# A change to a kernel

A Trainium2 kernel in Tile. Each change is traced through the code before it is run; then its result is given, and at the end why.

## The inputs

From the reference program:

~~~python
kernel_name = 'mk_flamingo_gated_d4_seqx_r8_c29ca9'
~~~

The reference program's inputs, by name, type and shape:

~~~text
x: float32 [16, 56, 256]
ctx_512: float32 [16, 1500, 64]
g_xattn: float32 [4]
g_ffn: float32 [4]
L0_xattn_Wq: float32 [256, 256]
L0_xattn_Wkv_expand: float32 [512, 64]
L0_xattn_Wout: float32 [256, 256]
L0_ffn_Wg: float32 [16, 256]
L0_ffn_W1: float32 [16, 176, 256]
L0_ffn_W2: float32 [16, 256, 176]
L0_ffn_W3: float32 [16, 176, 256]
L0_ffn_W1s: float32 [352, 256]
L0_ffn_W2s: float32 [256, 352]
L0_ffn_W3s: float32 [352, 256]
L1_xattn_Wq: float32 [2048, 256]
L1_xattn_w_kc_q: float32 [16, 128, 192]
L1_xattn_w_kc_kv: float32 [16, 128, 64]
L1_xattn_W_qr: float32 [16, 192, 64]
L1_xattn_W_kr: float32 [16, 64, 64]
L1_xattn_Wo: float32 [256, 2048]
L1_ffn_weight: float8_e4m3fn [256, 256]
L1_ffn_weight_scale: float32 []
L1_ffn_input_scale: bfloat16 []
L2_xattn_Wq: float32 [2048, 256]
L2_xattn_w_kc_q: float32 [16, 128, 192]
L2_xattn_w_kc_kv: float32 [16, 128, 64]
L2_xattn_W_qr: float32 [16, 192, 64]
L2_xattn_W_kr: float32 [16, 64, 64]
L2_xattn_Wo: float32 [256, 2048]
L2_ffn_router_w: float32 [256, 8]
L2_ffn_gate_w: float32 [8, 256, 512]
L2_ffn_up_w: float32 [8, 256, 512]
L2_ffn_down_w: float32 [8, 512, 256]
L3_xattn_Wq: float32 [2048, 256]
L3_xattn_w_kc_q: float32 [16, 128, 192]
L3_xattn_w_kc_kv: float32 [16, 128, 64]
L3_xattn_W_qr: float32 [16, 192, 64]
L3_xattn_W_kr: float32 [16, 64, 64]
L3_xattn_Wo: float32 [256, 2048]
L3_ffn_router_w: float32 [16, 256]
L3_ffn_expert_bias: float32 [16]
L3_ffn_gate_proj: float32 [16, 256, 224]
L3_ffn_up_proj: float32 [16, 256, 224]
L3_ffn_down_proj: float32 [16, 224, 256]
~~~

## The kernel

This version passes the check below. Parts that the changes do not touch are left out, as marked.

~~~python
from contextlib import ExitStack, contextmanager
import numpy as np
import concourse.bass as bass
import concourse.tile as tile
from concourse import mybir
from concourse._compat import with_exitstack
from concourse.masks import make_identity
F32 = mybir.dt.float32
BF16 = mybir.dt.bfloat16
I32 = mybir.dt.int32
U8 = mybir.dt.uint8
AF = mybir.ActivationFunctionType
ALU = mybir.AluOpType
AX = mybir.AxisListType
PSUM = bass.MemoryType.PSUM
B, S, D = 16, 56, 256
L, DC = 1500, 64
H = 16
TP = 2 * S
NT = B // 2
KP, KC = 125, 12
DQ = 192
QT = 128
# ... lines 24 to 36 left out
def flamingo_kernel(ctx: ExitStack, tc: tile.TileContext, d: dict, out: bass.AP):
# ... lines 38 to 40 left out
    const = ctx.enter_context(tc.tile_pool(name="const", bufs=1))
    wpool = ctx.enter_context(tc.tile_pool(name="wpool", bufs=2))
    stat = ctx.enter_context(tc.tile_pool(name="stat", bufs=2))
    psm = ctx.enter_context(tc.tile_pool(name="psm", bufs=2, space=PSUM))
    in_order = tc.keep_in_program_order
    def misc():
        return psm.tile([128, 512], F32, tag="m", name="m_ps")
# ... lines 48 to 56 left out
    ident = const.tile([128, 128], F32, name="ident")
# ... lines 58 to 61 left out
    xnT = const.tile([128, 2, NT, TP], F32, name="xnT")
# ... lines 63 to 66 left out
    def occupy(n, ps=None):
        ps = misc() if ps is None else ps
        for _ in range(n):
# ... lines 70 to 74 left out
    def inverse_root(pool, var, n=1):
        v = pool.tile([TP, 2, n], F32, name="v")
        half = pool.tile([TP, n], I32, name="halfbits")
        y = pool.tile([TP, n], F32, name="y")
        in_order(nc.vector.tensor_scalar(v[:, 0], var, EPS, None, ALU.add))
        in_order(nc.vector.tensor_scalar(half, v[:, 0].bitcast(I32), 1, None, ALU.logical_shift_right))
        in_order(nc.vector.tensor_scalar(y.bitcast(I32), half, -1.0, float(0x5F3759DF), ALU.mult, ALU.add))
        in_order(nc.vector.tensor_scalar(v[:, 0], v[:, 0], -0.5, None, ALU.mult))
        for i in range(3):
            if n == 1:
                in_order(nc.vector.tensor_scalar(v[:, 1], y, y, v[:, 0], ALU.mult, ALU.mult))
            else:
                in_order(nc.vector.tensor_tensor(v[:, 1], y, y, ALU.mult))
                in_order(nc.vector.tensor_tensor(v[:, 1], v[:, 1], v[:, 0], ALU.mult))
            in_order(nc.vector.scalar_tensor_tensor(y, v[:, 1], 1.5, y, ALU.add, ALU.mult))
            if i == 0:
                yield
                yield
                yield
        return y
    def inverse_root_now(pool, var, n):
        root = inverse_root(pool, var, n)
# ... lines 97 to 101 left out
    class Normed:
        def __init__(self, pool):
            self.pool, self.kept = pool, {}
        def stats(self, t):
            if t % 2 == 0:
                self.st = self.pool.tile([TP, 2, 6], F32, name="nst", bufs=4)
                self.mv = self.pool.tile([TP, 2, 2], F32, name="nmv", bufs=4)
            in_order(nc.vector.bn_stats(self.st[:, t % 2, :], x[:, t, :]))
            in_order(nc.vector.bn_aggr(self.mv[:, t % 2, :], self.st[:, t % 2, :]))
        def root(self, t):
            rstd = self.pool.tile([TP, 2], F32, name="nrstd", bufs=4)
            in_order(nc.vector.tensor_scalar(rstd, self.mv[:, :, 1], EPS, None, ALU.add))
            in_order(nc.scalar.activation(rstd, rstd, AF.Sqrt))
            self.kept[t] = self.mv, rstd
        def apply(self, t):
            mv, rstd = self.kept.pop(t)
            self.xn = self.pool.tile([TP, 2, D], F32, name="nxn")
            in_order(nc.vector.reciprocal(rstd, rstd))
            for u in range(2):
                in_order(nc.vector.tensor_scalar(
                    self.xn[:, u, :], x[:, t + u, :], mv[:, u, 0:1], rstd[:, u : u + 1], ALU.subtract, ALU.mult
                ))
        def turn(self, t, o=None):
            ps = misc()[:, 0 : 4 * TP].rearrange("p (k u c) -> p k u c", k=2, u=2)
            for u in range(2):
                for k in range(2):
                    in_order(nc.tensor.transpose(ps[:, k, u, :], self.xn[:, u, k * 128 : (k + 1) * 128], ident[0:TP, 0:TP]))
            in_order(nc.scalar.copy(xnT[:, :, t : t + 2, :] if o is None else o, ps))
    class Next:
        def __init__(self, l):
            self.l, self.whole, self.stack = l, ExitStack(), ExitStack()
            g = self.whole.enter_context(tc.tile_pool(name=f"g{l}", bufs=1, side="right", reuse_waits="tile"))
            self.G = g.tile([128, H // 2, D], F32, name="G")
            self.pool = self.stack.enter_context(tc.tile_pool(name=f"q{l}", bufs=2, side="right", reuse_waits="tile"))
            self.normed = Normed(self.pool)
            self.made = {}
        def absorb(self, *gs, idle=None):
            todo = [absorbing(self.l, g, self.G, self.pool, self.made, in_order) for g in gs]
            while todo:
                todo = [a for a in todo if next(a, self) is not self]
                if todo and idle is not None:
                    occupy(2, idle)
        def tile(self, t):
            n = self.normed
            n.stats(t)
            if t % 2 == 0 and t > 0:
                n.apply(t - 2)
                n.turn(t - 2)
            if t % 2 == 1:
                n.root(t - 1)
            if t == NT - 1:
                n.apply(t - 1)
                n.turn(t - 1)
# ... lines 155 to 169 left out
    def absorbing(l, g, G, pool, made, pin):
# ... lines 171 to 173 left out
        bufs = {1: 8, 2: 5, 3: 8}[l]
# ... lines 175 to 222 left out
        ps = misc()
        for j in range(2):
            pin(nc.tensor.matmul(ps[64 * j : 64 * j + 64, 0:D], wkv[:, j, :], wo[:, j, :], start=True, stop=True))
        pin(nc.scalar.copy(G[:, g, :], ps[:, 0:D]))
    def spread(qT, ps, g, half, engines=(0, 1, 1, 0), pin=lambda i: i):
        pv = ps.rearrange("p (t b s) -> p t b s", t=4, b=2)
        for a in range(2):
            qv = qT[:, 4 * half : 4 * half + 4, :].rearrange("p t (a s h) -> p t a h s", a=2, s=S)[:, :, a, g, :]
            for b in range(2):
                o, i = qv[64 * b : 64 * b + 64], pv[64 * a : 64 * a + 64, :, b, :]
                pin((nc.vector.tensor_copy, nc.scalar.copy)[engines[2 * a + b]](o, i))
    def queries(l, qT, G, pp, made):
        with ExitStack() as st:
            p1 = st.enter_context(tc.tile_pool(name=f"q{l}c", bufs=1, reuse_waits="tile"))
            ps_q = st.enter_context(tc.tile_pool(name=f"q{l}p", bufs=2, space=PSUM, reuse_waits="tile"))
            xT = xnT.rearrange("p k t c -> p k (t c)")
            if l == 2:
                cq = p1.tile([128, 2, S], F32, name="cq")
                sq = p1.tile([128, 2, S], F32, name="sq")
# ... lines 242 to 245 left out
            def project(g, half, M, later=False, engines=(0, 1, 1, 0)):
                pin = in_order if later else (lambda i: i)
                ps = misc()[:, 0 : 4 * TP] if later else ps_q.tile([128, 4 * TP], F32, name="q_ps")
# ... lines 249 to 251 left out
            def project_roped(g, half, M):
                rs = []
                for c in range(3):
# ... lines 255 to 264 left out
                    nc.gpsimd.tensor_tensor(r, r, o, ALU.add)
                    rs.append(r.rearrange("p n s -> p (n s)"))
# ... lines 267 to 281 left out
            for g, half in order:
                if g + 1 >= n and half == (0 if g >= n or l != 2 else 1) and g + 1 < H // 2:
                    for _ in absorbing(l, g + 1, G, pp, made, lambda i: i):
                        pass
# ... lines 286 to 296 left out
    def attention_mha(router, roping):
        with ExitStack() as st:
            ap1 = st.enter_context(tc.tile_pool(name="a0c", bufs=1))
            ap = st.enter_context(tc.tile_pool(name="a0", bufs=2))
            ps_s = st.enter_context(tc.tile_pool(name="a0s", bufs=1, space=PSUM))
            ps_t = st.enter_context(tc.tile_pool(name="a0t", bufs=2, space=PSUM))
            ps_k = st.enter_context(tc.tile_pool(name="a0k", bufs=1, space=PSUM))
# ... lines 304 to 309 left out
            k0 = ap1.tile([TP, NT, DC], F32, name="k0")
# ... lines 311 to 325 left out
            xn = ap1.tile([TP, 4, D], F32, name="xn")
# ... lines 327 to 331 left out
            in_order(nc.gpsimd.tensor_copy(identb, ident))
# ... lines 333 to 337 left out
            router.load_weights()
# ... lines 339 to 342 left out
            for _ in range(6):
                next(clear)
            for half in range(2):
                ps = turns()
                for i in range(4):
                    in_order(nc.tensor.transpose(ps[0:DC, i * TP : (i + 1) * TP], k0[:, 4 * half + i, :], ident[0:TP, 0:TP]))
                o = k0d[:, 8 * half : 8 * half + 8]
                i = bcast(ps[0:DC, 0 : 4 * TP].rearrange("p (n s) -> p n s", s=S), 2, 2)
                in_order(nc.scalar.copy(o, i))
            def keys(t):
# ... lines 353 to 355 left out
                for h in range(4):
                    i = ps[32 * h : 32 * h + 32].rearrange("p q (b s) -> p q b s", b=2)
                    in_order(nc.scalar.copy(kb[32 * h : 32 * h + 32, :, :, h, :], i))
# ... lines 359 to 369 left out
            def norm(half):
                mv = stat.tile([TP, 4, 2], F32, name="mv4")
                st = stat.tile([TP, 4, 6], F32, name="st4")
                for i in range(4):
                    in_order(nc.vector.bn_stats(st[:, i, :], x[:, 4 * half + i, :]))
                    in_order(nc.vector.bn_aggr(mv[:, i, :], st[:, i, :]))
                rstd = inverse_root_now(stat, mv[:, :, 1], 4)
                for i in range(4):
                    in_order(nc.vector.tensor_scalar(
                        xn[:, i, :], x[:, 4 * half + i, :], mv[:, i, 0:1], rstd[:, i : i + 1], ALU.subtract, ALU.mult
                    ))
            def turn_normed(half):
                for k in range(2):
                    ps = (turns, misc)[k]()
                    for i in range(4):
                        in_order(nc.tensor.transpose(ps[:, i * TP : (i + 1) * TP], xn[:, i, k * 128 : (k + 1) * 128], ident[0:TP, 0:TP]))
                    copy = nc.vector.tensor_copy if k == 0 else nc.scalar.copy
                    in_order(copy(xnT[:, k, 4 * half : 4 * half + 4, :].rearrange("p t c -> p (t c)"), ps[:, 0 : 4 * TP]))
            def queries(half):
                for q in range(4):
                    ps = (turns, misc)[q % 2]()[:, 0 : 4 * TP]
                    for k in range(2):
                        in_order(nc.tensor.matmul(
                            ps,
                            wq[:, k, q * 128 : (q + 1) * 128],
                            xnT[:, k, 4 * half : 4 * half + 4, :].rearrange("p t c -> p (t c)"),
# ... lines 396 to 399 left out
            class Pair:
                def __init__(self, t):
                    self.t = t
                def scores(self):
                    t = self.t
                    self.s = []
                    for u in range(2):
# ... lines 407 to 421 left out
                        self.s.append(s[:, 0:448].rearrange("p (h s) -> p h s", s=S))
                def shift(self):
                    self.mx = ap.tile([128, 2, 8], F32, name="mx")
                    self.p = ap.tile([128, 2, 8, S], F32, name="p0")
                    for u in range(2):
                        in_order(nc.vector.tensor_reduce(self.mx[:, u], self.s[u], AX.X, ALU.max))
                        in_order(nc.vector.tensor_tensor(self.p[:, u], self.s[u], bcast(self.mx[:, u], 2, S), ALU.subtract))
                def exps(self):
                    in_order(nc.scalar.activation(self.p, self.p, AF.Exp))
                def turned(self):
                    self.pT = ap.tile([TP, H // 2, 128], F32, name="pT0")
                    for u in range(2):
                        ps = turns()[0:TP, :].rearrange("p (g q) -> p g q", g=4)
                        for g in range(4):
                            in_order(nc.tensor.transpose(ps[:, g, :], self.p[:, u, 2 * g : 2 * g + 2, :].rearrange("p h s -> p (h s)"), ident))
                        copy = nc.scalar.copy if u == 0 else nc.vector.tensor_copy
                        in_order(copy(self.pT[:, 4 * u : 4 * u + 4, :], ps))
                def values(self):
                    self.c = misc()
# ... lines 441 to 451 left out
                def turn_context(self):
                    ps = misc()
                    for k in range(2):
                        in_order(nc.tensor.transpose(ps[:, 128 * k : 128 * k + 128], self.ctx[:, 4 * k : 4 * k + 4].rearrange("p g a c -> p (g a c)"), ident))
                    self.ctxT = ap.tile([128, 2, 2, S], F32, name="ctxT0")
                    in_order(nc.scalar.copy(self.ctxT, ps[:, 0:256].rearrange("p (k b s) -> p k b s", k=2, b=2)[:, :, :, 0:S]))
                def project(self):
                    self.o = misc()[0:TP, 0:D]
                    for k in range(2):
                        in_order(nc.tensor.matmul(self.o, self.ctxT[:, k].rearrange("p b s -> p (b s)"), wo[:, k, :], start=k == 0, stop=k == 1))
                def add(self):
                    in_order(nc.vector.scalar_tensor_tensor(
                        x[:, self.t, :], self.o, gates[0:TP, 0:1], x[:, self.t, :], ALU.mult, ALU.add
                    ))
            batches = [router.token_tiles(t, 2) for t in range(0, NT, 2)]
            def route(i, phase):
                k = i - 4 - "abc".index(phase)
                if k >= 0 and k % 2 == 0 and k // 2 < len(batches):
                    next(batches[k // 2])
            pairs = [Pair(t) for t in range(NT)]
            def at(i):
                return pairs[i] if 0 <= i < NT else None
# ... lines 474 to 480 left out
            for i in range(NT + 2):
                new, turn, last = at(i), at(i - 1), at(i - 2)
                if turn:
                    turn.turned()
                if last:
                    last.turn_context()
# ... lines 487 to 495 left out
                if turn:
                    turn.values()
                if last:
                    last.project()
                if turn:
                    turn.normalize()
                if last:
                    last.add()
# ... lines 504 to 506 left out
                if i + 1 < NT:
                    keys(i + 1)
                    pairs[i + 1].vb = make_values(i + 1)
                route(i, "c")
                route(i, "a")
                route(i, "b")
                route(i, "a")
                route(i, "b")
                if i < 4:
                    roping.rope(i)
                    roping.load(i + 2, nc.sync)
                    for _ in range(5):
                        next(clear, None)
                if i == 4:
# ... lines 521 to 527 stand in the diff
            def keys_again(t):
                kvTs[t] = kp.tile([128, L], F32, name="kvT")
                in_order(nc.sync.dma_start(kvTs[t], turned_kv[t]))
            ap1 = st.enter_context(tc.tile_pool(name=f"a{l}c", bufs=1, reuse_waits="tile"))
            qT = ap1.tile([128, NT, 8 * TP], F32, name="qT")
            G = nxt.G
            kvTs = {}
            kp = st.enter_context(tc.tile_pool(name=f"k{l}", bufs=2, reuse_waits="tile"))
            if l > 1:
                keys_again(0)
            left = queries(l, qT, G, nxt.pool, nxt.made)
            if not left:
                nxt.stack.close()
            for g in range(2 if l < 3 else 0):
                load_absorbed(l + 1, g)
            ap = st.enter_context(tc.tile_pool(name=f"a{l}", bufs=2, reuse_waits="tile"))
            dram_rd = st.enter_context(tc.tile_pool(name=f"a{l}d", bufs=3, space=bass.MemoryType.DRAM))
            ps_s = st.enter_context(tc.tile_pool(name=f"a{l}s", bufs=1, space=PSUM, reuse_waits="tile"))
# ... lines 546 to 551 left out
            nq = 8 * TP // QT
            def keys(t, z):
# ... lines 554 to 559 left out
                ps = misc()
                for c in range(4):
                    in_order(nc.tensor.transpose(
                        ps[:, c * KP : (c + 1) * KP], kv[:, t, 4 * z + c].rearrange("p b e -> p (b e)"), ident[0:KP, 0:KP]
                    ))
                in_order(nc.scalar.copy(kvTs[t][:, z * 4 * KP : (z + 1) * 4 * KP], ps[:, 0 : 4 * KP]))
                if z == 2:
                    in_order(nc.sync.dma_start(turned_kv[t], kvTs[t]))
            class Step:
                def __init__(self, t, j):
                    self.t, self.j = t, j
                def scores(self, z):
                    t, j = self.t, self.j
                    for b, o in enumerate((sp0[z], sp1[:, z, :])):
# ... lines 574 to 604 left out
                def invert(self):
# ... lines 606 to 610 left out
                    in_order(nc.gpsimd.tensor_tensor(d[:, 0:1], d[:, 0:1], d[:, 1:2], ALU.add))
                    in_order(nc.gpsimd.tensor_tensor(d[:, 2:3], d[:, 2:3], d[:, 0:1], ALU.add))
# ... lines 613 to 618 left out
                def turned(self, n):
# ... lines 620 to 622 left out
                    ps = sp0[n - 1] if 1 <= n <= 3 else misc()
                    ps = ps[0:KP, :].rearrange("p (c q) -> p c q", c=4)
                    for c in range(4):
                        k = (4 * z + c) * KP
                        in_order(nc.tensor.transpose(ps[:, c, :], self.p[b][:, k : k + KP], ident))
# ... lines 628 to 630 left out
                    else:
                        in_order(nc.scalar.copy(o, ps))
                def values(self):
                    self.pv = misc()[:, 0:QT]
# ... lines 635 to 639 left out
                def keep(self):
# ... lines 641 to 644 left out
                                cols = slice(lo - self.j * QT, hi - self.j * QT)
                                in_order(nc.vector.tensor_tensor(
                                    ctxs[self.t][64 * a : 64 * a + 64, b, lo - 448 * a : hi - 448 * a],
                                    self.pv[64 * b : 64 * b + 64, cols],
                                    self.rep[64 * b : 64 * b + 64, cols],
                                    ALU.mult,
                                ))
            def project(t):
                ctxT = ctxs.pop(t)
                ps = misc()
                for h in range(H // 2):
                    in_order(nc.tensor.matmul(ps[0:TP, 0:D], ctxT.rearrange("p b (s h) -> p h (b s)", s=S)[:, h, :], G[:, h, :], start=h == 0, stop=h == H // 2 - 1))
                yield
                in_order(nc.vector.scalar_tensor_tensor(x[:, t, :], ps[0:TP, 0:D], gates[0:TP, l : l + 1], x[:, t, :], ALU.mult, ALU.add))
# ... lines 659 to 664 stand in the diff
                return steps[i] if 0 <= i < n else None
            for z in range(3 if l == 1 else 0):
                keys(0, z)
            after = iter(())
            for k in range(n + 2):
                new, turn, val = at(k), at(k - 1), at(k - 2)
                if new:
                    if new.j == 0:
                        ctxs[new.t] = ap.tile([128, 2, H // 2 * S], F32, name="ctxT")
                    for z in range(3):
                        new.scores(z)
                        new.maxima0(z)
                    if new.t + 1 < NT and new.j in (2, 3, 4):
                        keys(new.t + 1, new.j - 2)
                next(after, None)
# ... lines 680 to 682 left out
                next(after, None)
                next(after, None)
                if val:
                    val.values()
                    val.keep()
                for i in range(6):
                    if new and i == 2:
                        new.exps1()
                        new.invert()
                    if turn:
                        turn.turned(i)
                if k == 0:
                    if left:
                        left.pop(0)(engines=(0, 0, 0, 0))
                        left.pop(0)(engines=(0, 0, 0, 0))
# ... lines 698 to 713 stand in the diff
            self.cos = pool.tile([KP, KC, DC], F32, name="cos")
            self.sin = pool.tile([KP, KC, DC], F32, name="sin")
        def load(self, t, queue, pool=None):
            if t == 0:
                in_order(queue.dma_start(self.cos, d["cos_k"]))
                in_order(queue.dma_start(self.sin, d["sin_k"]))
            self.raw[t] = (pool or self.pool).tile([KP, 2, KC, DC], F32, name="raw", bufs=2)
            in_order(queue.dma_start(self.raw[t], d["ctx"][2 * t : 2 * t + 2].rearrange("b (p c) e -> p b c e", c=KC)))
        def parts(self, t):
            hd = DC // 2
            raw = self.raw.pop(t)
            o = kv[:, t].rearrange("p c b e -> p b c e")
            in_order(nc.gpsimd.tensor_tensor(o, raw, bcast(self.cos, 1, 2), ALU.mult))
            yield
            for h in range(2):
# ... lines 729 to 731 left out
                in_order(nc.gpsimd.tensor_tensor(o[:, :, :, mine], o[:, :, :, mine], rot, ALU.add))
                yield
        def rope(self, t):
            for _ in self.parts(t):
                pass
        def rest(self, st):
            late = st.enter_context(tc.tile_pool(name="rope2", bufs=1, reuse_waits="tile"))
            for t in range(6, NT):
                self.load(t, nc.sync, late)
            for t in range(4, NT):
                yield from self.parts(t)
    class Router:
        def __init__(self, l, keep, temporary):
            self.l, self.keep, self.temporary = l, keep, temporary
            self.pool = temporary.enter_context(tc.tile_pool(name=f"r{l}", bufs=1))
            self.n_e, _, _, self.top, self.n_t, self.n_sure = MOE[l]
            self.wr = keep.tile([128, 2, self.n_e], F32, name="wr")
            self.weight = keep.tile([TP, NT, self.top], F32, name="weight")
            if l == 3:
                self.bias = keep.tile([TP, self.n_e], F32, name="bias")
# ... lines 752 to 757 left out
        def token_tile(self, t):
            l, n_e, top, pool = self.l, self.n_e, self.top, self.pool
            st = pool.tile([TP, 6], F32, name="st")
            mv = pool.tile([TP, 2], F32, name="mv")
            in_order(nc.vector.bn_stats(st, x[:, t, :]))
            in_order(nc.vector.bn_aggr(mv, st))
            rstd = yield from inverse_root(pool, mv[:, 1:2])
            xr = pool.tile([TP, top, DX], F32, name="xr")
            in_order(nc.vector.tensor_scalar(xr[:, 0, 0:D], x[:, t, :], mv[:, 0:1], rstd, ALU.subtract, ALU.mult))
# ... lines 767 to 769 left out
            for j in range(1, top):
                copy = nc.gpsimd.tensor_copy if j == 3 else nc.scalar.copy
                in_order(copy(xr[:, j, 0:D], xr[:, 0, 0:D]))
            ps = misc()
            for k in range(2):
                in_order(nc.tensor.transpose(ps[:, k * TP : (k + 1) * TP], xr[:, 0, k * 128 : (k + 1) * 128], ident[0:TP, 0:TP]))
            xt = pool.tile([128, 2, TP], F32, name="xt")
            in_order(nc.scalar.copy(xt, ps[:, 0 : 2 * TP].rearrange("p (k c) -> p k c", k=2)))
# ... lines 778 to 780 left out
            lg = misc()[0:TP, 0:n_e]
# ... lines 782 to 788 left out
            else:
                in_order(nc.vector.tensor_tensor(p, lg, self.bias, ALU.add))
# ... lines 791 to 799 left out
            if l == 2:
                in_order(nc.vector.tensor_scalar(p, p, 1.0, None, ALU.add))
# ... lines 802 to 812 left out
            in_order(nc.gpsimd.tensor_tensor(gt, gt, eq, ALU.add))
# ... lines 814 to 816 left out
            in_order(nc.vector.tensor_reduce(rank, gt, AX.X, ALU.add))
# ... lines 818 to 820 left out
            before = misc()[0:TP, 0:n_e]
# ... lines 822 to 826 left out
            if t > 0:
                in_order(nc.vector.tensor_tensor(total, sel, self.total, ALU.add))
# ... lines 829 to 832 left out
            in_order(nc.vector.tensor_tensor(place, before, small[0:TP, C_BASE : C_BASE + n_e], ALU.add))
# ... lines 834 to 837 left out
            sloti = pool.tile([TP, top], I32, name="sloti")
            in_order(nc.vector.tensor_tensor(is_j, bcast(rank, 1, top), bcast(small[0:TP, C_J : C_J + top], 2, n_e), ALU.is_equal))
            in_order(nc.vector.tensor_tensor(prod, is_j, bcast(place, 1, top), ALU.mult))
            in_order(nc.vector.tensor_reduce(slot, prod, AX.X, ALU.add))
            in_order(nc.vector.tensor_copy(sloti, slot))
            flat = rows.rearrange("a p c -> (a p) c")
            for j in range(top):
# ... lines 845 to 847 left out
                for o in self.sent:
                    tc.declare_no_dep(i.ins, o.ins, reason="different rows: a place is given once")
                self.sent.append(i)
                in_order(i)
            in_order(nc.vector.tensor_tensor(is_j, is_j, bcast(p, 1, top), ALU.mult))
            in_order(nc.vector.tensor_reduce(self.weight[:, t, :], is_j, AX.X, ALU.add))
            yield "end"
        def token_tiles(self, t, n):
# ... lines 856 to 858 left out
            st, mv = tmp("st", 6), tmp("mv", 2)
            for u in range(n):
                in_order(nc.vector.bn_stats(st[:, u, :], x[:, t + u, :]))
                in_order(nc.vector.bn_aggr(mv[:, u, :], st[:, u, :]))
            yield
            rstd = inverse_root_now(pool, mv[:, :, 1], n)
            xr = tmp("xr", top, DX, bufs=2)
            for u in range(n):
                in_order(nc.vector.tensor_scalar(
                    xr[:, u, 0, 0:D], x[:, t + u, :], mv[:, u, 0:1], rstd[:, u : u + 1], ALU.subtract, ALU.mult
                ))
            yield
            ps = misc()
            for u in range(n):
                for k in range(2):
                    c = (2 * u + k) * TP
                    in_order(nc.tensor.transpose(ps[:, c : c + TP], xr[:, u, 0, k * 128 : (k + 1) * 128], ident[0:TP, 0:TP]))
                c = C_D4 + 4 * (t + u)
                in_order(nc.gpsimd.tensor_copy(xr[:, u, :, D : D + 1], small[0:TP, c : c + top].unsqueeze(2)))
            in_order(nc.scalar.copy(xnT[:, :, t : t + n, :], ps[:, 0 : 2 * n * TP].rearrange("p (u k c) -> p k u c", u=n, k=2)))
            yield
            lg = misc()[0:TP, 0 : n * n_e].rearrange("p (u e) -> p u e", u=n)
            for u in range(n):
                for k in range(2):
                    in_order(nc.tensor.matmul(lg[:, u, :], xnT[:, k, t + u, :], self.wr[:, k, :], start=k == 0, stop=k == 1))
# ... lines 884 to 886 left out
            in_order(nc.vector.tensor_tensor(p, lg, bcast(top_p, 2, n_e), ALU.subtract))
            in_order(nc.scalar.activation(p, p, AF.Exp))
            yield
            in_order(nc.vector.tensor_reduce(sum_p, p, AX.X, ALU.add))
# ... lines 891 to 897 left out
            in_order(nc.vector.tensor_tensor(gt, gt, eq, ALU.add))
            in_order(nc.vector.tensor_reduce(rank, gt, AX.X, ALU.add))
# ... lines 900 to 902 left out
            for u in range(n):
                if so_far[u] is None:
                    in_order(nc.vector.tensor_copy(total[:, u], sel[:, u]))
                else:
                    in_order(nc.vector.tensor_tensor(total[:, u], sel[:, u], so_far[u], ALU.add))
                so_far.append(total[:, u])
            self.total = so_far[n]
            yield
            for u in range(n):
                in_order(nc.scalar.copy(xr[:, u, 1:top, 0:D], bcast(xr[:, u, 0, 0:D], 1, top - 1)))
            yield
            before = misc()[0:TP, 0 : n * n_e].rearrange("p (u e) -> p u e", u=n)
            for u in range(n):
                in_order(nc.tensor.matmul(before[:, u, :], small[0:TP, C_U : C_U + TP], sel[:, u, :], start=True, stop=so_far[u] is None))
                if so_far[u] is not None:
# ... lines 918 to 922 left out
            sloti = pool.tile([TP, 2, top], I32, name="sloti")[:, 0:n]
            in_order(nc.vector.tensor_tensor(place, before, bcast(small[0:TP, C_BASE : C_BASE + n_e], 1, n), ALU.add))
            in_order(nc.vector.tensor_tensor(prod, is_j, bcast(place, 2, top), ALU.mult))
            in_order(nc.vector.tensor_reduce(slot, prod, AX.X, ALU.add))
            in_order(nc.vector.tensor_copy(sloti, slot))
            flat = rows.rearrange("a p c -> (a p) c")
            for u in range(n):
                for j in range(top):
# ... lines 931 to 933 left out
                    for o in self.sent:
                        tc.declare_no_dep(i.ins, o.ins, reason="different rows: a place is given once")
                    self.sent.append(i)
                    in_order(i)
            in_order(nc.vector.tensor_tensor(is_j, is_j, bcast(p, 2, top), ALU.mult))
            in_order(nc.vector.tensor_reduce(self.weight[:, t : t + n, :], is_j, AX.X, ALU.add))
            yield "end"
        def table(self):
            n_e, n_t, pool, keep = self.n_e, self.n_t, self.pool, self.keep
# ... lines 943 to 945 left out
            ps = misc()
            in_order(nc.tensor.matmul(ps[0:n_c, 0:1], rep.rearrange("p e c -> p (e c)"), ones[0:TP, 0:1], start=True, stop=True))
            left = pool.tile([n_c, 2], F32, name="left")
            in_order(nc.vector.tensor_scalar(left[:, 0:1], ps[0:n_c, 0:1], small[0:n_c, C_C : C_C + 1], None, ALU.subtract))
            in_order(nc.vector.tensor_scalar(left[:, 1:2], left[:, 0:1], 0.0, None, ALU.is_gt))
            ps = misc()
            in_order(nc.tensor.matmul(ps[0:n_c, 0:1], small[0:n_c, C_U : C_U + n_c], left[:, 1:2], start=True, stop=True))
# ... lines 953 to 955 left out
            in_order(nc.vector.tensor_scalar(hot[:, 0, :], small[0:n_c, C_ROW : C_ROW + n_t], pos, left[:, 1:2], ALU.is_equal, ALU.mult))
            in_order(nc.vector.tensor_scalar(hot[:, 1, :], hot[:, 0, :], left[:, 0:1], None, ALU.mult))
            ps = misc()
            for i, c in enumerate((C_E, C_CAND)):
                in_order(nc.tensor.matmul(ps[0:1, i * 64 : i * 64 + n_t], small[0:n_c, c : c + 1], hot[:, 0, :], start=True, stop=True))
            in_order(nc.tensor.matmul(ps[0:1, 128:129], ones[0:n_c, 0:1], left[:, 1:2], start=True, stop=True))
            self.tab = keep.tile([1, 2, n_t], I32, name="tab")
            in_order(nc.vector.tensor_copy(self.tab, ps[0:1, 0:128].rearrange("p (i n) -> p i n", i=2)[:, :, 0:n_t]))
            self.live = keep.tile([1, 1], I32, name="live")
            in_order(nc.vector.tensor_copy(self.live, ps[0:1, 128:129]))
            ps = misc()
            in_order(nc.tensor.matmul(ps[:, 0:n_t], ones[0:n_c, :], hot[:, 1, :], start=True, stop=True))
            self.mask = keep.tile([128, n_t], F32, name="mask")
            in_order(nc.vector.tensor_scalar(self.mask, ps[:, 0:n_t], small[:, C_P : C_P + 1], FAR, ALU.is_le, ALU.mult))
        def finish_weights(self):
            if self.l == 3:
                red = self.pool.tile([TP, NT], F32, name="red")
                nc.vector.tensor_reduce(red, self.weight, AX.X, ALU.add)
# ... lines 974 to 982 left out
    def moe(r, nxt=None, tail=None, rest=None):
# ... lines 984 to 987 left out
        with ExitStack() as st:
            right = st.enter_context(ExitStack())
            side = {"side": "right"} if l == 0 else {}
            def pool(name, bufs, **kw):
                stack = right if "side" in kw else st
                return stack.enter_context(tc.tile_pool(name=f"f{l}{name}", bufs=bufs, reuse_waits="tile", **kw))
            pw, pp = pool("w", 4, **side), pool("", 3, **side)
            ps_h = pool("h", 2 if l == 2 else 4, space=PSUM)
            ps_o = pool("o", 2, space=PSUM)
# ... lines 997 to 1016 left out
            def turn(i, xt):
                ps = misc()
                for k in range(2):
                    in_order(nc.tensor.transpose(ps[:, k * 128 : (k + 1) * 128], xt[:, k * 128 : (k + 1) * 128], ident))
                xT = pp.tile([128, 2, 128], F32, name="xT")
                in_order(nc.scalar.copy(xT.rearrange("p k c -> p (k c)"), ps[:, 0:256]))
                to = pp.tile([128, 1], I32, name="to", bufs=5)
                in_order(nc.vector.tensor_scalar(to, xt[:, D : D + 1], r.mask[:, i : i + 1], None, ALU.add))
                return xT, to
# ... lines 1026 to 1037 left out
            def turn_hidden(h):
                ps = misc()
                for f in range(nf):
                    in_order(nc.tensor.transpose(ps[0:ft, f * 128 : (f + 1) * 128], h[:, f * ft : (f + 1) * ft], ident))
# ... lines 1042 to 1046 left out
            def down(hT, wd, to):
                ps = ps_o.tile([128, D], F32, name="y_ps")
# ... lines 1049 to 1051 left out
                in_order(nc.scalar.copy(y, ps))
# ... lines 1053 to 1057 left out
                sent.append(i)
                in_order(i)
            between = []
            if l == 0:
                sh = Shared(pool, ps_h, ps_o, side)
                now = [part for e in range(2) for part in sh.parts(e, 0)]
                between = [part for e in range(2) for part in sh.parts(e, 1)]
                before, last = tail
                next(last)
                now[0][0]()
                next(before)
                next(last)
                next(last)
                next(before)
                next(last)
                next(last)
                now[1][0]()
                next(last)
                r.table()
                next(last)
                next(last)
                next(last)
# ... lines 1080 to 1083 left out
            def tiles(lo, hi, weights, loads, during=None):
                for i in range(lo + len(loads), min(lo + 3, hi)):
                    weights.append(load_weights(i))
                    loads.append(load_rows(i))
                xs, hs, hTs = {lo: turn(lo, loads[0])}, {}, {}
                for i in range(lo, hi + 2):
                    if i + 3 < hi:
                        loads.append(load_rows(i + 3))
                        weights.append(load_weights(i + 3))
                    if i < hi:
                        hs[i] = hidden(xs[i][0], weights[i - lo][0])
                    if lo + 1 <= i <= hi:
                        hTs[i - 1] = turn_hidden(hs.pop(i - 1))
                    if i + 1 < hi:
                        xs[i + 1] = turn(i + 1, loads[i + 1 - lo])
                    if i >= lo + 2:
                        down(hTs.pop(i - 2), weights[i - 2 - lo][1], xs.pop(i - 2)[1])
                    if during:
                        during(i)
            def during(i):
                if l == 2 and i == 3:
                    load_absorbed(3, 2)
                if i % 3 == 0 and rest:
                    next(rest, None)
                if i % 4 == 3 and between:
                    for work in between.pop(0):
                        work()
                ahead = n_sure - 3 - i
                if ahead >= 0 and ahead % 2 == 0 and ahead // 2 < len(by_pe):
                    t = by_pe[len(by_pe) - 1 - ahead // 2]
                    diag[t] = pd.tile([TP, top, TP], F32, name=f"diag{t}")
                    for j in range(top):
                        in_order(nc.gpsimd.tensor_scalar(diag[t][:, j, :], ident[0:TP, 0:TP], r.weight[:, t, j : j + 1], None, ALU.mult))
            weights, loads = [], []
            if l == 0:
# ... lines 1119 to 1126 left out
                rest = rest(st)
                next(rest)
                pd = pool("d", 1)
                r.finish_weights()
            else:
# ... lines 1132 to 1134 left out
                if l == 2:
                    nxt.absorb(0)
            tiles(0, n_sure, weights, loads, during)
            for _ in rest or ():
                pass
# ... lines 1140 to 1142 left out
            if nxt:
                nxt.absorb(*((0, 1) if l == 0 else (1, 2)), idle=ps_h.tile([128, nb, 512], F32, tag="gu_ps", name="idle_ps")[:, 0, :])
            right.close()
            pt = pool("t", NT, **side)
            back = []
            for t in range(NT):
                back.append(pt.tile([TP, top, D], F32, name="back"))
# ... lines 1150 to 1152 left out
            def add_up(t):
# ... lines 1154 to 1157 left out
                else:
                    ps = ps_o.tile([TP, D], F32, tag="y_ps", name="sum_ps")
# ... lines 1160 to 1164 left out
            for t in range(NT):
                y = back[t]
                if t + 2 < NT:
                    add_up(t + 2)
                if t in by_pe:
                    in_order(nc.vector.tensor_tensor(x[:, t, :], x[:, t, :], sums.pop(t), ALU.add))
                else:
                    for j in range(top):
                        in_order(nc.vector.scalar_tensor_tensor(x[:, t, :], y[:, j, :], r.weight[:, t, j : j + 1], x[:, t, :], ALU.mult, ALU.add))
                if l == 3:
                    in_order(nc.scalar.dma_start(out_d[:, t, :], x[:, t, :]))
                if nxt:
                    nxt.tile(t)
                if l == 2 and t in (2, 4):
                    occupy(8)
    class Shared:
        def __init__(self, pool, ps_h, ps_o, side):
            self.ps_h, self.ps_o = ps_h, ps_o
# ... lines 1183 to 1185 left out
            for e in range(2):
# ... lines 1187 to 1190 left out
                self.w.append((wgu, wd))
        def parts(self, e, half):
            wgu, wd = self.w[e]
            made = {}
            def multiply(f):
                if f == 0:
                    made["hT"] = self.pp.tile([88, 2, 4 * TP], F32, name="shT")
                made[f] = []
                for s in range(2):
                    ps = self.ps_h.tile([88, 4 * TP], F32, tag="gu_ps", name="sgu_ps")
                    for k in range(2):
                        in_order(nc.tensor.matmul(
                            ps,
                            wgu[:, k, s, f * 88 : (f + 1) * 88],
                            xnT[:, k, 4 * half : 4 * half + 4, :].rearrange("p t c -> p (t c)"),
                            start=k == 0,
                            stop=k == 1,
                        ))
                    made[f].append(ps)
# ... lines 1210 to 1213 left out
            def down(v):
                ps = self.ps_o.tile([TP, D], F32, tag="y_ps", name="sy_ps")
# ... lines 1216 to 1218 left out
                in_order(nc.vector.scalar_tensor_tensor(x[:, t, :], ps, gates[0:TP, 4:5], x[:, t, :], ALU.mult, ALU.add))
# ... lines 1220 to 1222 left out
            return [[lambda f=f: multiply(f), lambda f=f: activate(f)] for f in range(2)] + [[lambda v=v: both(v)] for v in (0, 2)]
    def fp8_matrix(w8, sc):
        with tc.tile_pool(name="f1d", bufs=1, side="right", reuse_waits="tile") as p1:
            wb = p1.tile([128, 2, D], U8, name="wb")
            in_order(nc.sync.dma_start(wb, d["L1_w8"].rearrange("(k p) o -> p k o", p=128)))
            si = p1.tile([128, 1], BF16, name="si")
            in_order(nc.sync.dma_start(sc[:, 0:1], d["L1_weight_scale"].to_broadcast([128, 1])))
            in_order(nc.sync.dma_start(si, d["L1_input_scale"].to_broadcast([128, 1])))
            wi = p1.tile([128, 2, D], I32, name="wi")
            mag = p1.tile([128, 2, D], I32, name="mag")
            bits = p1.tile([128, 2, D], I32, name="bits")
            tmp = p1.tile([128, 2, D], F32, name="tmp")
            in_order(nc.vector.tensor_copy(wi, wb))
            yield
            in_order(nc.vector.tensor_scalar(mag, wi, 0x7F, None, ALU.bitwise_and))
            yield
            in_order(nc.vector.tensor_scalar(bits, mag, 960.0, None, ALU.add))
            yield
            in_order(nc.vector.tensor_scalar(bits, bits, 20, None, ALU.logical_shift_left))
            yield
            val = bits.bitcast(F32)
            in_order(nc.vector.tensor_scalar(w8, val, -(2.0**-6), None, ALU.add))
            yield
            in_order(nc.vector.tensor_scalar(tmp, mag, 8.0, None, ALU.is_lt))
            yield
            in_order(nc.vector.tensor_tensor(w8, w8, tmp, ALU.mult))
            yield
            in_order(nc.vector.tensor_tensor(w8, w8, val, ALU.add))
            yield
            in_order(nc.vector.tensor_scalar(tmp, wi, 128.0, -2.0, ALU.is_ge, ALU.mult))
            yield
            in_order(nc.vector.scalar_tensor_tensor(w8, tmp, 1.0, w8, ALU.add, ALU.mult))
            yield
            in_order(nc.vector.tensor_copy(sc[:, 1:2], si))
            yield
            in_order(nc.vector.reciprocal(sc[:, 2:3], sc[:, 1:2]))
            yield
            in_order(nc.vector.tensor_tensor(sc[:, 3:4], sc[:, 0:1], sc[:, 1:2], ALU.mult))
# ... lines 1261 to 1314 stand in the diff
            yield Router(l, keep, temporary)
    with tc.tile_pool(name="rope", bufs=1) as rope, routed(0) as r:
        roping = Roping(rope)
# ... lines 1318 to 1329 stand in the diff
        nxt = Next(3)
        moe(r, nxt)
    with routed(3) as r:
        attention_mla(3, nxt, r)
        nxt.whole.close()
        moe(r)
def _rope_tables(n, dim):
    inv = (np.float32(1.0) / np.float32(10000.0) ** (np.arange(0, dim, 2, dtype=np.float32) / np.float32(dim))).astype(np.float32)
    f = np.arange(n, dtype=np.float32)[:, None] * inv[None, :]
    sin, cos = np.repeat(np.sin(f), 2, axis=-1), np.repeat(np.cos(f), 2, axis=-1)
    half = dim // 2
    sin = np.concatenate([-sin[:, :half], sin[:, half:]], axis=-1)
    return sin.astype(np.float32), cos.astype(np.float32)
def _constants():
# ... lines 1344 to 1356 left out
    token = np.arange(NT)[None, :] * TP + p[:, None]
# ... lines 1358 to 1377 left out
def _gate_up(gate, up):
    e, _, f = gate.shape
    return np.stack([gate.reshape(e, 2, 128, f), up.reshape(e, 2, 128, f)], axis=3).transpose(0, 2, 1, 3, 4)
def _down(w, ft):
    e, f, _ = w.shape
# ... lines 1383 to 1435 left out
def kernel(**inputs):
    import concourse.bacc as bacc
    from concourse.bass_utils import run_bass_kernel_spmd
# ... lines 1439 to 1450 left out
~~~

## The check

Each version is built for the chip and then run in the instruction-level simulator with its race detector on. The run must end, and the outputs must be finite and agree with the reference within bounds. A version can fail by a data race, a semaphore race, a deadlock, NaN or inf, wrong values, a read of memory that it has not written, or a refusal by the build. The simulator fills memory that was never written with NaN and refuses most reads of bytes that still belong to an earlier tile. Tile gives a tile its slot at its first write; tiles of one tag take their slots in the order in which the code first writes them, while other ready work may be reordered; a deadlock over slots is found when the kernel is built.

## Change 1, to the kernel above

~~~diff
--- before.py
+++ after.py
@@ -521,7 +521,7 @@
                     load_absorbed(1, 0)
                     load_absorbed(1, 1)
             return batches[2:]
-    def attention_mla(l, nxt, router=None, behind=None):
+    def attention_mla(l, nxt, router=None, behind=None, tail=None):
         with ExitStack() as st:
             if router is not None:
                 router.load_weights()
@@ -659,6 +659,8 @@
                 yield
                 if router is not None:
                     yield from router.token_tile(t)
+                if tail is not None:
+                    yield from tail(t)
             steps = [Step(t, j) for t in range(NT) for j in range(nq)]
             n = len(steps)
             def at(i):
@@ -698,16 +700,23 @@
                     occupy(8 if l != 2 else 24)
                 elif left:
                     left.pop(0)()
+                    left.pop(0)()
                     if not left:
                         nxt.stack.close()
-                if behind and k >= nq:
-                    next(behind, None)
+                elif behind and k > 3:
+                    for _ in range(3):
+                        next(behind, None)
                 if val and val.j == nq - 1:
                     for _ in after:
                         pass
                     after = project(val.t)
-            for _ in after:
-                pass
+            if tail is None:
+                for _ in after:
+                    pass
+            else:
+                next(after)
+                next(after)
+            return after
     class Roping:
         def __init__(self, pool):
             self.pool, self.raw = pool, {}
@@ -1261,54 +1270,47 @@
             yield
             in_order(nc.vector.tensor_tensor(sc[:, 3:4], sc[:, 3:4], gates[:, 5:6], ALU.mult))
             yield
-    def fp8_linear(w8, sc, nxt):
-        with ExitStack() as st:
-            p1 = st.enter_context(tc.tile_pool(name="f1c", bufs=2, reuse_waits="tile"))
-            ps_o = st.enter_context(tc.tile_pool(name="f1o", bufs=4, space=PSUM, reuse_waits="tile"))
-            normed = Normed(p1)
-            products = {}
-            def quantize(t):
-                normed.apply(t)
-                v = normed.xn
-                c = p1.tile([TP, 2, D], F32, name="c8")
-                in_order(nc.vector.tensor_scalar(v, v, sc[0:TP, 2:3], None, ALU.mult))
-                in_order(nc.vector.tensor_scalar(v, v, 448.0, -448.0, ALU.min, ALU.max))
-                in_order(nc.vector.tensor_scalar(c.bitcast(I32), v.bitcast(I32), 0x7F800000, None, ALU.bitwise_and))
-                in_order(nc.vector.tensor_scalar(c, c, 2.0**-6, 1.5 * 2.0**20, ALU.max, ALU.mult))
-                in_order(nc.vector.tensor_tensor(v, v, c, ALU.add))
-                in_order(nc.vector.tensor_tensor(v, v, c, ALU.subtract))
-            def multiply(t):
-                x8 = p1.tile([128, 2, 2, TP], F32, name="x8T")
-                normed.turn(t, x8)
-                products[t] = []
-                for u in range(2):
-                    ps = ps_o.tile([TP, D], F32, name="o_ps")
-                    for k in range(2):
-                        in_order(nc.tensor.matmul(ps, x8[:, k, u, :], w8[:, k, :], start=k == 0, stop=k == 1))
-                    products[t].append(ps)
-            def add(t):
-                for u, ps in enumerate(products.pop(t)):
-                    in_order(nc.vector.scalar_tensor_tensor(x[:, t + u, :], ps, sc[0:TP, 3:4], x[:, t + u, :], ALU.mult, ALU.add))
-            for t in range(0, NT, 2):
-                normed.stats(t)
-                normed.stats(t + 1)
-                normed.root(t)
-            idle = st.enter_context(tc.tile_pool(name="f1i", bufs=1, space=PSUM, reuse_waits="tile"))
-            nxt.absorb(0, 1, idle=idle.tile([128, 512], F32, name="idle_ps"))
-            for t in range(0, NT + 4, 2):
-                if t < NT:
-                    quantize(t)
-                    multiply(t)
-                if t in (2, 4):
-                    nxt.absorb(t // 2 + 1)
-                if 2 <= t < NT + 2:
-                    add(t - 2)
-                    nxt.normed.stats(t - 2)
-                    nxt.normed.stats(t - 1)
-                    nxt.normed.root(t - 2)
-                if t >= 4:
-                    nxt.normed.apply(t - 4)
-                    nxt.normed.turn(t - 4)
+    def fp8_tile(t, w8, sc, pool):
+        def normed():
+            st = pool.tile([TP, 6], F32, name="st")
+            mv = pool.tile([TP, 2], F32, name="mv")
+            in_order(nc.vector.bn_stats(st, x[:, t, :]))
+            in_order(nc.vector.bn_aggr(mv, st))
+            rstd = yield from inverse_root(pool, mv[:, 1:2])
+            v = pool.tile([TP, D], F32, name="xn")
+            in_order(nc.vector.tensor_scalar(v, x[:, t, :], mv[:, 0:1], rstd, ALU.subtract, ALU.mult))
+            return v
+        def turn(v, o):
+            ps = misc()[:, 0 : 2 * TP].rearrange("p (k c) -> p k c", k=2)
+            for k in range(2):
+                in_order(nc.tensor.transpose(ps[:, k, :], v[:, k * 128 : (k + 1) * 128], ident[0:TP, 0:TP]))
+            in_order(nc.scalar.copy(o, ps))
+        v = yield from normed()
+        c = pool.tile([TP, D], F32, name="c8")
+        in_order(nc.vector.tensor_scalar(v, v, sc[0:TP, 2:3], None, ALU.mult))
+        in_order(nc.vector.tensor_scalar(v, v, 448.0, -448.0, ALU.min, ALU.max))
+        yield
+        yield
+        yield
+        in_order(nc.vector.tensor_scalar(c.bitcast(I32), v.bitcast(I32), 0x7F800000, None, ALU.bitwise_and))
+        in_order(nc.vector.tensor_scalar(c, c, 2.0**-6, 1.5 * 2.0**20, ALU.max, ALU.mult))
+        in_order(nc.vector.tensor_tensor(v, v, c, ALU.add))
+        in_order(nc.vector.tensor_tensor(v, v, c, ALU.subtract))
+        yield
+        x8 = pool.tile([128, 2, TP], F32, name="x8T")
+        turn(v, x8)
+        yield
+        yield
+        yield
+        ps = misc()[0:TP, 0:D]
+        for k in range(2):
+            in_order(nc.tensor.matmul(ps, x8[:, k, :], w8[:, k, :], start=k == 0, stop=k == 1))
+        yield
+        in_order(nc.vector.scalar_tensor_tensor(x[:, t, :], ps, sc[0:TP, 3:4], x[:, t, :], ALU.mult, ALU.add))
+        yield
+        v = yield from normed()
+        yield "last"
+        turn(v, xnT[:, :, t, :])
     @contextmanager
     def routed(l):
         with tc.tile_pool(name=f"r{l}c", bufs=1) as keep, ExitStack() as temporary:
@@ -1318,12 +1320,20 @@
         tail = attention_mha(r, roping)
         nxt = Next(1)
         moe(r, nxt, tail, roping.rest)
-    with tc.tile_pool(name="f1w", bufs=1, reuse_waits="tile") as keep:
-        matrix = keep.tile([128, 2, D], F32, name="w8"), keep.tile([128, 4], F32, name="sc")
-        attention_mla(1, nxt, behind=fp8_matrix(*matrix))
+    with ExitStack() as keep:
+        f1w = keep.enter_context(tc.tile_pool(name="f1w", bufs=1, reuse_waits="tile"))
+        matrix = f1w.tile([128, 2, D], F32, name="w8"), f1w.tile([128, 4], F32, name="sc")
+        parts8 = keep.enter_context(tc.tile_pool(name="f1c", bufs=1, reuse_waits="tile"))
+        left = attention_mla(1, nxt, behind=fp8_matrix(*matrix), tail=lambda t: fp8_tile(t, *matrix, parts8))
         nxt.whole.close()
         nxt = Next(2)
-        fp8_linear(*matrix, nxt)
+        with tc.tile_pool(name="f1i", bufs=1, space=PSUM, reuse_waits="tile") as idle:
+            nxt.absorb(0, 1, idle=idle.tile([128, 512], F32, name="idle_ps"))
+            for i in range(12):
+                next(left)
+            nxt.absorb(2)
+            for _ in left:
+                pass
     with routed(2) as r:
         attention_mla(2, nxt, r)
         nxt.whole.close()
~~~

### Trace

1. The hunks, in order.
- H1: `attention_mla` gains `tail=None`.
- H2: `project(t)` continues into `tail(t)` after its add into `x[:, t, :]`.
- H3: the `elif left:` branch pops two closures per trip instead of one. `behind` moves into the `elif` chain, with `k > 3` and three `next` calls per trip. With a tail, the final drain becomes two `next(after)` calls, and `after` is returned.
- H4: `fp8_linear` goes, with pools `f1c` (bufs 2), `f1o` (4 PSUM tiles) and `f1i`, and its absorbs of groups 0, 1, 2, 3. `fp8_tile` comes in. It uses tags `st`, `mv`, `v`, `halfbits`, `y`, `xn`, `c8`, `x8T` in a bufs=1 pool and `misc()` PSUM. It reads `w8` and `sc`, and writes `x[:, t, :]` and `xnT[:, :, t, :]`.
- H5: `f1w` and `f1c` open around `attention_mla(1, ...)`. After it come `Next(2)`, `absorb(0, 1)`, twelve `next(left)`, `absorb(2)` and a drain.

2. The double pop. `left` comes from `queries`, whose tail is left out, so its length cannot be counted. At k = 0 two closures are popped if `left` is not empty. From k = 1 the old code popped one per trip, the new code two.
- Can the second `left.pop(0)` meet an empty list? Only with an odd length.
- The closures are `project(g, half, M, later=True)`.
- `Step.scores` at k = 0 reads `qT[:, 0, ...]`, whose columns are `(a s h)` and interleave all groups h. So tile 0 needs every group's half 0 before k = 0, and the deferred items are probably half 1 only, one per group.
- Their count is not printed. Parity stays open, and an odd count would stop the trace with a Python error.

3. Timing of `behind`. nq = 896 / 128 = 7 and n = 56 steps. `fp8_matrix` has 14 yields, so the 15th `next` closes its pool.
- With three per trip from k = 4, or later if `left` is still non-empty, it finishes at k = 8 at the earliest.
- `after = project(0)` is set when val = at(k − 2) has j = 6, which is k = 8.
- At k = 9 three printed `next(after)` calls run (lines 680 to 682 are left out): the matmuls, the add, then the first part of `normed`, up to the first yield in `inverse_root`. k = 10 takes two empty yields, then finishes the root, writes `xn`, and reads `sc[0:TP, 2:3]`.
- At most 8 items in `left` leave 6 after k = 0, emptied at k = 3. Even 16 items empty by k = 7, and `behind` then runs k = 8 to 12; `sc[:, 2:3]` is the twelfth or thirteenth step and would come too late in that case only.
- The condition `k > 3` matches an empty list by k = 3, so `sc` and `w8` are traced as written before k = 10.

4. Pool order. `f1d` opens on the right side at the first `next(behind)`. The `elif` chain guarantees `left` is empty, so `nxt.stack.close()` has already released `q1`. `f1d` closes at the 15th call, before `nxt.whole.close()`. The right-side stack holds.

5. Yield count of `project` with tail: 2, then 3 (root), 3, 1, 3, 1, 1, 3, 1, which totals 18. Seven trips at three calls give 21, and the drain loop covers any remainder.
- Last tile: `project(7)` is created at k = 57, and two calls issue the matmuls and the add before the attention pools close. `ctxT` and `G` are not read afterwards, so `nxt.whole.close()` is safe.
- Twelve more calls reach yield 14, the one after the fp8 add. Count: yields 3–5 root, 6–8, 9, 10–12, 13 after the matmul, 14 after the add. None hits StopIteration, and no `misc()` tile is left open when `absorb(2)` starts.

6. Do open `misc()` tiles deadlock over slots? Tag `m` has two slots. `ps` of the fp8 matmul lives across one yield.
- Calls fall three per trip: k+0 gives yields 1–3, then 4–6, 7–9, 10–12, 13–15, 16–18. The matmul is the first call of its trip and the add the second, with lines 680 to 682 between them.
- The projection's `ps` has the same position: allocated in call one, read in call two. One other `misc()` in between takes the second slot and does not wait on this one.
- `turn` allocates, writes and copies out in one call.
- If the unprinted lines hold more calls, the positions shift, and this stays unchecked.

7. bufs=1 tags. `normed` runs twice per tile. The second `xn` waits for the transposes of the first, which were issued earlier in program order. `y` is read by the normalising `tensor_scalar` before the next root is allocated. Each reuse waits only on earlier instructions, so no cycle forms.

8. The write to `xnT[:, :, t, :]` during attention 1. The deferred projections read `xnT` and are all traced by about k = 3. The first write comes near k = 15, and Tile tracks that write-after-read. Layer 2's `queries` reads all eight tiles after the final drain. Shapes agree: `[128, 2, TP]` on both sides. `nxt.normed` of `Next(2)` simply goes unused.

9. The dropped `absorb(3)`. The old layer 2 entered `queries` with groups 0 to 3 made; now 0 to 2.
- The line `if g + 1 >= n and half == (0 if g >= n or l != 2 else 1) and g + 1 < H // 2` absorbs any group from n upward.
- Layers 1 and 3 enter with 2 and 3 groups, which fits n being taken from `made`. With n = 3, g = 2 absorbs group 3 at half 1.
- A fixed n of 4 for layer 2 would leave group 3 missing. The line that sets n is left out, as is the loading of group 3's weights in `absorbing`.

10. Legality and space.
- Each new VectorE instruction has at most one PSUM tensor input (`ps`), and its SBUF operands start at partition 0.
- Each matmul group has `start=k == 0` in its own `misc()` tile. The Trainium skill, page "PSUM — Partial Sum Buffer", warns against two open groups in one bank, and none arises here.
- `f1i` opens after the attention PSUM pools close.
- `f1c` adds about 1024 + 1024 + 896 bytes plus small tiles per partition during attention 1. The total cannot be formed.

11. Numerics. The bit-trick root with three Newton steps replaces Sqrt and reciprocal, a difference near fp32 rounding. A few values may round to a neighbouring fp8 step, as they could before.

12. Weighing. No printed line shows a certain fault. Among the open points are the parity of `left`, the value of n for layer 2, and about 3 KiB more SBUF; each of these would show as a refusal at build. The riskiest new access is the read of `sc[0:TP, 2:3]` near k = 10, closed by three `next(behind, None)` per trip from k = 4. The forecast is a pass.

Verdict before the run: it passes the check (chance of passing: 57 in 100).

### Result

The version passed the check. It also gave the right result on a Trainium2 chip.

## Why change 1 passed

A near version read memory that it had not written, or went out of bounds:

~~~text
RuntimeError: Attempt to read data for sbuf tensor sc_3517 (id: 609) accessed memory that's potentially conflicting with
  - cos_98 (line 721, id: 17)
~~~

From that version to this one:

~~~diff
--- before.py
+++ after.py
@@ -701,8 +701,10 @@
                 elif left:
                     left.pop(0)()
+                    left.pop(0)()
                     if not left:
                         nxt.stack.close()
-                if behind and k >= nq:
-                    next(behind, None)
+                elif behind and k > 3:
+                    for _ in range(3):
+                        next(behind, None)
                 if val and val.j == nq - 1:
                     for _ in after:
~~~

The riskiest place is the read of `sc[0:TP, 2:3]` in `fp8_tile`, now traced inside the attention loop. The rule is Tile's own: it builds dependencies from the order in which accesses are traced, so the write must be traced before the read.

`nc.vector.reciprocal(sc[:, 2:3], sc[:, 1:2])` is the 12th `next(behind)`. With `elif behind and k > 3:` and `for _ in range(3):`, and `left` empty by k = 3 (its length is not printed), that call falls at k = 7. The 14th and last write falls at k = 8, ahead of `after = project(val.t)` for tile 0 in the same trip.

The near version kept `if behind and k >= nq:` with one call per trip, so the reciprocal came at k = 18. Tile 0's tail reads the column at k = 10 by the printed calls, and no later than the drain at k = 15. The message shows `sc_3517` read while its bytes still belonged to `cos_98`. It names no column, but column 2 is the first unwritten one to be read: the add that reads `sc[0:TP, 3:4]` needs `ps`, which is computed from the result of the read of column 2. The near version on a chip: not run.

The same slow line was safe in the original kernel because `fp8_linear` read `sc` only after `attention_mla` returned, and `behind` had ended at k = 21.

The trace in hindsight. The forecast was right. Step 3 decided it, and step 12 named the read and the three calls per trip that cover it.

A false step. Step 3 says the write "would come too late in that case only", meaning 16 items in `left`. With 14 items `left` empties at k = 6, `behind` starts at k = 7, and the 12th call lands at k = 10, after that trip's read. The reciprocal is the twelfth call.

Steps 2, 3 and 8 guessed the length of `left`; step 6 rested on the unprinted lines between the `next(after, None)` calls; step 9 on the unprinted n. The pass settles the parity of `left`, group 3 in layer 2, the `misc()` slots and SBUF space.

To carry over. When the reader of a tile moves into a loop where a generator writes that tile a few `next` calls per trip, count the trip of each column's write and the trip of its first read, and check that the write is traced first.
